# A change to a kernel

A Trainium2 kernel in Tile for eight cores. Each change is traced through the code before it is run; then its result is given, and at the end why.

## The inputs

From the reference program:

~~~python
kernel_name = 'mk_adaln_d1_jaxref_r8_e971c3'
~~~

The reference program's inputs, by name, type and shape, before any split over the cores:

~~~text
L0_attn_x: bfloat16 [1, 2048, 256]
L0_attn_w_qa: bfloat16 [256, 96]
L0_attn_q_a_norm_w: bfloat16 [96]
L0_attn_w_qb: bfloat16 [96, 3072]
L0_attn_w_kva: bfloat16 [256, 128]
L0_attn_kv_a_norm_w: bfloat16 [64]
L0_attn_w_kvb: bfloat16 [64, 4096]
L0_attn_w_o: bfloat16 [2048, 256]
L0_ffn_w_gate: bfloat16 [256, 8]
L0_ffn_wi_0: bfloat16 [8, 256, 128]
L0_ffn_wi_1: bfloat16 [8, 256, 128]
L0_ffn_wo: bfloat16 [8, 128, 256]
L0_c: bfloat16 [1, 256]
L0_wmod: bfloat16 [256, 1536]
~~~

## The kernel

This version passes the check below.

~~~python
import numpy as np
import ml_dtypes
import concourse.bass as bass
from concourse import mybir
BF = mybir.dt.bfloat16
F32 = mybir.dt.float32
ALU = mybir.AluOpType
ACTF = mybir.ActivationFunctionType
GROUPS = [list(range(8))]
S, D, H, NB = 2048, 256, 16, 16
QL, KL, DN, DR = 96, 64, 128, 64
SCALE = 1.0 / np.sqrt(192.0)
def input_shard_spec():
    ax = ("core_a", "core_b", "hbm")
    return {
        "L0_attn_w_qb": (None, ax),
        "L0_attn_w_kvb": (None, ax),
        "L0_attn_w_o": (ax, None),
    }
def _tables():
    inv = (1.0 / (10000.0 ** (np.arange(0, DR, 2, dtype=np.float32) / DR))).astype(np.float32)
    fr = np.outer(np.arange(S, dtype=np.float32), inv)
    emb = np.concatenate((fr, fr), -1)
    cos, sin = np.cos(emb), np.sin(emb)
    tok = np.concatenate((cos, sin), -1).reshape(2, 8, 8, 16, 128)
    tok = tok.transpose(2, 1, 3, 0, 4).reshape(8, 128, 2, 128)
    tra = np.stack((cos.T, sin.T), 1).reshape(DR, 2, 4, 512).transpose(2, 0, 1, 3)
    tra = np.concatenate((tra, tra), 1)
    con = np.zeros((128, 11, 128), np.float32)
    con[:, 0] = np.eye(128)
    con[:, 1] = np.triu(np.ones((128, 128)))
    con[:, 2] = -1e30 * np.tril(np.ones((128, 128)), -1)
    for e in range(8):
        con[e, 3 + e, :] = 1.0
    b = ml_dtypes.bfloat16
    return tok.astype(b), tra.astype(b), con.astype(b)
def kernel(tc, ins, outs):
    nc = tc.nc
    out = outs[0][0]
    x = ins["L0_attn_x"][0]
    tok_np, tra_np, con_np = _tables()
    tok_d = nc.inline_tensor(tok_np, name="tok_tab")
    tra_d = nc.inline_tensor(tra_np, name="tra_tab")
    con_d = nc.inline_tensor(con_np, name="con_tab")
    with tc.sbuf_pool(name="w", bufs=1) as wp, tc.sbuf_pool(name="a", bufs=2) as ap_, \
            tc.psum_pool(name="ps", bufs=1) as pp:
        def wt(shape, dt=BF, name=None):
            return wp.tile(shape, dt, name=name)
        def mm_ps(shape, dt=F32):
            return pp.tile(shape, dt, name="mm", tag="mm", bufs=2)
        pid = nc.sync.partition_id()
        xv = x.rearrange("(b r p) d -> r b p d", r=8, p=16)
        idt = wt([128, 3, 128], name="idt")
        esel = wt([128, 8, 128], name="esel")
        xt = [wt([128, D], name=f"xt{j}") for j in range(2)]
        cs = wt([128, 2, 128], name="cs")
        cT = wt([128, 2], name="cT")
        wmA = wt([128, 2, 512], name="wmA")
        wmB = wt([128, 2, 1024], name="wmB")
        wcat = wt([128, 2, 288], name="wcat")
        wqb = wt([QL, 384], name="wqb")
        wkvb = wt([KL, 512], name="wkvb")
        wo_a = wt([128, 2, 256], name="wo_a")
        wqn_b = wt([QL, 1], name="wqn_b")
        wkn_b = wt([KL, 1], name="wkn_b")
        wqn = wt([QL, 1], F32, name="wqn")
        wkn = wt([128, 1], F32, name="wkn")
        tra = [wt([128, 2, 512], name=f"tra{j}") for j in range(4)]
        wg = wt([128, 2, 8], name="wg")
        wi0 = [wt([128, 8, 128], name=f"wi0{k}") for k in range(2)]
        wi1 = [wt([128, 8, 128], name=f"wi1{k}") for k in range(2)]
        wo = wt([128, 8, 256], name="wo")
        wm = ins["L0_wmod"][:, :].rearrange("(k p) n -> p k n", p=128)
        nc.scalar.dma_start(out=cT[:], in_=ins["L0_c"][0].rearrange("(k p) -> p k", p=128))
        nc.scalar.dma_start(out=wmA[:], in_=wm[:, :, 0:512])
        nc.sync.dma_start(out=xt[0][:], in_=xv[bass.ds(pid, 1), 0:8])
        nc.sync.dma_start(out=idt[:], in_=con_d[:, 0:3, :])
        nc.sync.dma_start(out=wcat[:, :, 96:224], in_=ins["L0_attn_w_kva"][:, :].rearrange("(k p) n -> p k n", p=128))
        nc.sync.dma_start(out=wcat[:, :, 0:96], in_=ins["L0_attn_w_qa"][:, :].rearrange("(k p) n -> p k n", p=128))
        nc.sync.dma_start(out=cs[:], in_=tok_d[bass.ds(pid, 1)].rearrange("o p j d -> (o p) j d"))
        nc.sync.dma_start(out=xt[1][:], in_=xv[bass.ds(pid, 1), 8:16])
        nc.gpsimd.dma_start(out=wqn_b[:], in_=ins["L0_attn_q_a_norm_w"][:].rearrange("(p o) -> p o", o=1))
        nc.gpsimd.dma_start(out=wkn_b[:], in_=ins["L0_attn_kv_a_norm_w"][:].rearrange("(p o) -> p o", o=1))
        nc.sync.dma_start(out=wqb[:], in_=ins["L0_attn_w_qb"][:, :])
        nc.sync.dma_start(out=wkvb[:], in_=ins["L0_attn_w_kvb"][:, :])
        nc.sync.dma_start(out=tra[0][:], in_=tra_d[0])
        nc.sync.dma_start(out=tra[1][:], in_=tra_d[1])
        nc.sync.dma_start(out=wmB[:], in_=wm[:, :, 512:1536])
        nc.sync.dma_start(out=wo_a[:], in_=ins["L0_attn_w_o"][:, :].rearrange("(h p) n -> p h n", p=128))
        nc.sync.dma_start(out=tra[2][:], in_=tra_d[2])
        def after(dma, dep):
            tc.add_manual_dep(dma.ins, dep.ins.name,
                              mybir.DependencyInfo(mybir.DependencyClass.Sync, mybir.DependencyReason.DATA),
                              reason="bulk load after the gather's operands")
        bulk = [
            (wo[:], ins["L0_ffn_wo"][:, :, :].rearrange("e p n -> p e n")),
            (tra[3][:], tra_d[3]),
            (wg[:], ins["L0_ffn_w_gate"][:, :].rearrange("(k p) n -> p k n", p=128)),
            (wi0[0][:], ins["L0_ffn_wi_0"][:, 0:128, :].rearrange("e p m -> p e m")),
            (wi0[1][:], ins["L0_ffn_wi_0"][:, 128:256, :].rearrange("e p m -> p e m")),
            (wi1[0][:], ins["L0_ffn_wi_1"][:, 0:128, :].rearrange("e p m -> p e m")),
            (wi1[1][:], ins["L0_ffn_wi_1"][:, 128:256, :].rearrange("e p m -> p e m")),
            (esel[:], con_d[:, 3:11, :]),
        ]
        def load_after(dep):
            if bulk:
                dst, src = bulk.pop(0)
                after(nc.sync.dma_start(out=dst, in_=src), dep)
        ident = idt[:, 0]
        tri = idt[:, 1]
        nhalf = wt([128, 2], F32, name="nhalf")
        nc.gpsimd.memset(nhalf[:], -0.5)
        th = wt([128, 2], F32, name="th")
        nc.scalar.activation(out=th[:], in_=cT[:], func=ACTF.Tanh, scale=0.5)
        sc2 = wt([128, 2], F32, name="sc2")
        nc.vector.scalar_tensor_tensor(out=sc2[:], in0=th[:], scalar=1.0, in1=cT[:], op0=ALU.add, op1=ALU.mult)
        sc = wt([128, 2], name="sc")
        nc.vector.tensor_scalar(out=sc[:], in0=sc2[:], scalar1=0.5, scalar2=None, op0=ALU.mult)
        mod = wt([128, 8], F32, name="mod")
        def modcols(wm_, col0, dst):
            ps = mm_ps([128, 4])
            for m in range(4):
                for k in range(2):
                    nc.tensor.matmul(ps[:, m:m + 1], wm_[:, k, col0 + 128 * m:col0 + 128 * m + 128], sc[:, k:k + 1],
                                     start=(k == 0), stop=(k == 1))
            nc.vector.tensor_copy(out=mod[:, dst:dst + 2], in_=ps[:, 0:2])
            nc.vector.tensor_scalar(out=mod[:, dst + 2:dst + 4], in0=ps[:, 2:4], scalar1=1.0, scalar2=None, op0=ALU.add)
        modcols(wmA, 0, 0)
        def rot_cols(dst, src, n):
            d = dst.rearrange("p k (i two) -> p k i two", two=2)
            s = src.rearrange("p k (i two) -> p k i two", two=2)
            nc.gpsimd.tensor_scalar(out=d[:, :, :, 0], in0=s[:, :, :, 1], scalar1=-1.0, scalar2=0.0, op0=ALU.mult, op1=ALU.add)
            nc.gpsimd.tensor_copy(out=d[:, :, :, 1], in_=s[:, :, :, 0])
        rot_cols(wcat[:, :, 224:288], wcat[:, :, 160:224], 64)
        def ln_stats(src, sl, tag):
            st = ap_.tile([128, 6], F32, name="st" + tag)
            nc.vector.bn_stats(out=st[sl], in_=src[sl])
            mv = ap_.tile([128, 2], F32, name="mv" + tag)
            nc.vector.bn_aggr(out=mv[sl], in_=st[sl])
            rs = ap_.tile([128, 1], F32, name="rs" + tag)
            nc.gpsimd.tensor_scalar(out=rs[sl], in0=mv[sl, 1:2], scalar1=1e-5, scalar2=None, op0=ALU.add)
            nc.gpsimd.tensor_tensor(out=rs[sl], in0=rs[sl], in1=nhalf[sl, 0:1], op=ALU.pow)
            return mv, rs
        def ln_apply(src, stats, mi, sl, hT, psum, tag, split):
            mv, rs = stats
            xn = ap_.tile([128, 256], BF, name="xn" + tag)
            nc.vector.tensor_scalar(out=xn[sl], in0=src[sl], scalar1=mv[sl, 0:1], scalar2=rs[sl], op0=ALU.subtract, op1=ALU.mult)
            for k in range(2):
                ps = psum([128, 128], BF)
                nc.tensor.transpose(ps[:, sl], xn[sl, 128 * k:128 * k + 128], idt[sl, 0, sl])
                if k and split:
                    nc.scalar.activation(out=hT[k][:, sl], in_=ps[:, sl], func=ACTF.Identity, scale=mod[:, mi + 3:mi + 4],
                                         bias=mod[:, mi + 1:mi + 2])
                else:
                    nc.vector.tensor_scalar(out=hT[k][:, sl], in0=ps[:, sl], scalar1=mod[:, mi + 2 + k:mi + 3 + k],
                                            scalar2=mod[:, mi + k:mi + k + 1], op0=ALU.mult, op1=ALU.add)
        kq = [wt([128, 8, 256], name=f"kq{j}") for j in range(2)]
        va = [wt([128, 8, 72], name=f"va{j}") for j in range(2)]
        wvo_all = wt([128, 8, 256], name="wvo_all")
        nc.vector.memset(wkn[:], 1.0)
        nc.vector.tensor_copy(out=wkn[0:64], in_=wkn_b[:])
        nc.vector.tensor_copy(out=wqn[:], in_=wqn_b[:])
        ya = [wt([128, n, 256], name=f"ya{n}{k}") for k, n in enumerate((8, 8))]
        o_in = [wt([128, 8, 128], name=f"oin{g}") for g in range(2)]
        mine = [wt([128, 256], name=f"mine{j}") for j in range(2)]
        kt = [wt([128, 128], name=f"kt{j}") for j in range(2)]
        kT = [wt([128, 4, 8, 16], name=f"kT{i}") for i in range(4)]
        wn = wt([96, 128], name="wn")
        wc = wt([96, 2, 64], name="wc")
        wr = wt([96, 2, 64], name="wr")
        def big(shape, dt=F32):
            return pp.tile(shape, dt, name="s", tag="s", bufs=4)
        def warm(n):
            for _ in range(n):
                ps = big([128, 512])
                nc.tensor.matmul(ps[:], ident, tra[0][:, 0], start=True, stop=True)
        def p1_a(j):
            return ln_stats(xt[j], slice(0, 128), "p")
        def p1_b(j, stats):
            hT = [ap_.tile([128, 128], BF, name=f"hT{k}p") for k in range(2)]
            ln_apply(xt[j], stats, 0, slice(0, 128), hT, mm_ps, "p", True)
            return hT
        def p1_c(j, hT):
            y = big([128, 288])
            for k in range(2):
                nc.tensor.matmul(y[:], hT[k][:], wcat[:, k], start=(k == 0), stop=(k == 1))
            ss = ap_.tile([128, 2], F32, name="ss")
            junk = ap_.tile([128, 96], F32, name="junk")
            nc.scalar.activation(out=junk[:], in_=y[:, 0:96], func=ACTF.Square, scale=float(96 ** -0.5), accum_out=ss[:, 0:1])
            nc.scalar.activation(out=junk[:, 0:64], in_=y[:, 96:160], func=ACTF.Square, scale=0.125, accum_out=ss[:, 1:2])
            kr = ap_.tile([128, 128], F32, name="kr")
            nc.vector.tensor_tensor(out=kr[:], in0=y[:, 160:288], in1=cs[:, j], op=ALU.mult)
            nc.vector.tensor_tensor(out=kt[j][:, 64:128], in0=kr[:, 0:64], in1=kr[:, 64:128], op=ALU.add)
            rr = ap_.tile([128, 2], F32, name="rr")
            nc.gpsimd.tensor_scalar(out=rr[:], in0=ss[:], scalar1=1e-6, scalar2=None, op0=ALU.add)
            nc.gpsimd.tensor_tensor(out=rr[:], in0=rr[:], in1=nhalf[:, 0:2], op=ALU.pow)
            return y, rr
        def p1_d(j, y, rr):
            qn = ap_.tile([128, 96], BF, name="qn")
            nc.vector.tensor_scalar(out=kt[j][:, 0:64], in0=y[:, 96:160], scalar1=rr[:, 1:2], scalar2=None, op0=ALU.mult)
            nc.vector.tensor_scalar(out=qn[:], in0=y[:, 0:96], scalar1=rr[:, 0:1], scalar2=None, op0=ALU.mult)
            return qn
        def p1_e(j, qn):
            ps = big([128, 2, 128], BF)
            nc.tensor.transpose(ps[:, 0], kt[j][:], ident)
            nc.tensor.transpose(ps[0:96, 1], qn[:], ident)
            nc.vector.tensor_scalar(out=mine[j][:, 0:128], in0=ps[:, 0], scalar1=wkn[:], scalar2=None, op0=ALU.mult)
            return nc.scalar.activation(out=mine[j][0:96, 128:256], in_=ps[0:96, 1], func=ACTF.Copy, scale=wqn[:])
        cc, sems = None, []
        def send(dst, src, **pat):
            sem = sems.pop(0)
            inc = cc.remote_dma_broadcast_einops(dst, src, remote_sem=sem, **pat)
            cc.wait_inc(sem, inc, acquire=[dst])
        def gather(j):
            send(kq[j][:], mine[j][:], repeat="R p f -> S p R f")
            send(va[j][:, :, 0:64], kt[j][:, 0:64], repeat="R (b p) l -> S (R p) b l", sizes=dict(p=16))
        def kview(i):
            j, c = divmod(i, 2)
            return kq[j][:, :, 0:128].rearrange("q r (b p) -> q b r p", p=16)[:, 4 * c:4 * c + 4]
        def absorb_T():
            ps = mm_ps([128, 4, 128], BF)
            for h in range(2):
                nc.tensor.transpose(ps[:, h, 0:96], wqb[:, 192 * h:192 * h + 128], idt[0:96, 0, 0:96])
                nc.tensor.transpose(ps[:, 2 + h, 0:64], wkvb[:, 256 * h:256 * h + 128], idt[0:64, 0, 0:64])
                nc.tensor.transpose(ps[:, 2 + h, 64:128], wkvb[:, 256 * h + 128:256 * h + 256], idt[0:64, 0, 0:64])
            wT = wt([128, 4, 128], name="wT")
            nc.scalar.copy(out=wT[:, 0:2, 0:96], in_=ps[:, 0:2, 0:96])
            nc.scalar.copy(out=wT[:, 2:4], in_=ps[:, 2:4])
            return wT
        def absorb_mm():
            ps = mm_ps([128, 2, 64])
            for h in range(2):
                nc.tensor.matmul(ps[0:96, h], wT[:, h, 0:96], wT[:, 2 + h, 0:64], start=True, stop=True)
            nc.scalar.copy(out=wn[:], in_=ps[0:96].rearrange("p h n -> p (h n)"))
        wog = wt([128, 8, 256], name="wog")
        ga = wt([128, 256], F32, name="ga")
        gb = wt([128, 256], F32, name="gb")
        def late_weights():
            scb = wt([128, 2, 128], name="scb")
            for k in range(2):
                nc.vector.tensor_copy(out=scb[:, k], in_=sc[:, k:k + 1].broadcast_to([128, 128]))
            modcols(wmB, 256, 4)
            for col0, g, nm in ((0, ga, "ga"), (768, gb, "gb")):
                ps = mm_ps([128, 256])
                for k in range(2):
                    nc.tensor.matmul(ps[:], scb[:, k], wmB[:, k, col0:col0 + 256], start=(k == 0), stop=(k == 1))
                mg = wt([128, 256], F32, name=nm + "m")
                sg = wt([128, 256], F32, name=nm + "s")
                nc.vector.tensor_scalar(out=sg[:], in0=ps[:], scalar1=0.0, scalar2=2.0, op0=ALU.is_ge, op1=ALU.mult)
                nc.vector.tensor_scalar(out=sg[:], in0=sg[:], scalar1=-1.0, scalar2=None, op0=ALU.add)
                nc.vector.tensor_tensor(out=mg[:], in0=ps[:], in1=sg[:], op=ALU.mult)
                nc.vector.scalar_tensor_tensor(out=g[:], in0=mg[:], scalar=0.25, in1=sg[:], op0=ALU.max, op1=ALU.mult)
                yield
            ps = mm_ps([128, 256])
            for h in range(2):
                nc.tensor.matmul(ps[64 * h:64 * h + 64], wT[:, 2 + h, 64:128], wo_a[:, h], start=True, stop=True)
            wkn2 = wt([128, 1], F32, name="wkn2")
            wvo = wt([128, 256], name="wvo")
            nc.vector.tensor_copy(out=wkn2[0:64], in_=wkn_b[:])
            nc.vector.tensor_copy(out=wkn2[64:128], in_=wkn_b[:])
            nc.vector.scalar_tensor_tensor(out=wvo[:], in0=ps[:], scalar=wkn2[:], in1=ga[:], op0=ALU.mult, op1=ALU.mult)
            send(wvo_all[:], wvo[:], repeat="R p f -> S p R f")
            yield
            for e in range(8):
                nc.gpsimd.tensor_tensor(out=wog[:, e], in0=wo[:, e], in1=gb[:], op=ALU.mult)
            yield
        qts = {}
        rcs = wt([128, 4, 2, 4, 1], F32, name="rcs")
        def qproj(i):
            j, c = divmod(i, 2)
            qa = kq[j][0:96, :, 128:256].rearrange("q r (b p) -> q b r p", p=16)[:, 4 * c:4 * c + 4]
            qt = ap_.tile([128, 2, 512], BF, name="qt")
            qts[i] = qt
            t = []
            for k, w in enumerate((wc, wr)):
                ps = mm_ps([128, 512])
                nc.tensor.matmul(ps[:], w[:].rearrange("p h n -> p (h n)"), qa, start=True, stop=True)
                t_ = ap_.tile([128, 512], BF, name=f"t{k}")
                nc.vector.tensor_tensor(out=t_[:], in0=ps[:], in1=tra[i][:, k], op=ALU.mult)
                t.append(t_)
            yield
            pn = mm_ps([128, 512])
            nc.tensor.matmul(pn[:], wn[:], qa, start=True, stop=True)
            for h in range(2):
                if i < 2:
                    nc.scalar.copy(out=qt[0:64, h], in_=pn[64 * h:64 * h + 64])
                else:
                    nc.vector.tensor_copy(out=qt[0:64, h], in_=pn[64 * h:64 * h + 64])
                nc.vector.tensor_tensor(out=qt[64:128, h], in0=t[0][64 * h:64 * h + 64], in1=t[1][64 * h:64 * h + 64], op=ALU.add)
            yield
        okn = wt([1, 8], F32, name="okn")
        def count_safe():
            f = ap_.tile([128, 32], F32, name="f")
            r = rcs[:].rearrange("p i h s o -> p (i h s o)")
            nc.vector.tensor_scalar(out=f[:], in0=r, scalar1=float(np.exp(-60.0)), scalar2=None, op0=ALU.is_ge)
            f2 = ap_.tile([128, 32], F32, name="f2")
            cnt = ap_.tile([128, 1], F32, name="cnt")
            nc.vector.scalar_tensor_tensor(out=f2[:], in0=r, scalar=float(np.exp(50.0)), in1=f[:], op0=ALU.is_le,
                                           op1=ALU.mult, accum_out=cnt[:])
            cntb = ap_.tile([128, 1], BF, name="cntb")
            nc.vector.tensor_copy(out=cntb[:], in_=cnt[:])
            return cntb
        def share_safe(cntb):
            ps = mm_ps([1, 1])
            nc.tensor.matmul(ps[:], cntb[:], ones[:], start=True, stop=True)
            mine_ok = wt([1, 1], F32, name="mine_ok")
            nc.vector.tensor_copy(out=mine_ok[:], in_=ps[:])
            send(okn[:], mine_ok[:], repeat="R p f -> S p (R f)")
        def unsafe_flag():
            tot = ap_.tile([1, 1], F32, name="tot")
            nc.vector.reduce_sum(out=tot[:], in_=okn[:], axis=mybir.AxisListType.X)
            flag = wt([1, 1], mybir.dt.int32, name="flag")
            nc.vector.tensor_scalar(out=flag[:], in0=tot[:], scalar1=float(8 * 128 * 32), scalar2=None, op0=ALU.is_lt)
            return flag
        def exact(i):
            qt = qts[i]
            mx = ap_.tile([128, 8], F32, name="mx")
            for h in range(2):
                for sb in range(4):
                    part = ap_.tile([128, 4], F32, name="part")
                    for c in range(i + 1):
                        nk = 512 if c < i else 128 * sb + 128
                        ps = big([128, 512])
                        nc.tensor.matmul(ps[:, 0:nk], qt[:, h, 128 * sb:128 * sb + 128],
                                         kT[c][:].rearrange("q b r p -> q (b r p)")[:, 0:nk], start=True, stop=c < i)
                        if c == i:
                            nc.tensor.matmul(ps[:, 128 * sb:nk], idt[:, 2], ident, start=False, stop=True)
                        nc.vector.reduce_max(out=part[:, c:c + 1], in_=ps[:, 0:nk], axis=mybir.AxisListType.X)
                    nc.vector.reduce_max(out=mx[:, 4 * h + sb:4 * h + sb + 1], in_=part[:, 0:i + 1], axis=mybir.AxisListType.X)
            ng = ap_.tile([128, 8], BF, name="ng")
            nc.vector.tensor_scalar(out=ng[:], in0=mx[:], scalar1=-1.0, scalar2=None, op0=ALU.mult)
            ps = mm_ps([8, 128], BF)
            nc.tensor.transpose(ps[:], ng[:], ident)
            ngT = ap_.tile([8, 128], BF, name="ngT")
            nc.vector.tensor_copy(out=ngT[:], in_=ps[:])
            o = pp.tile([128, 2, 512], F32, name="o")
            ot = o[:, :, 0:260].rearrange("p h (s l) -> p h s l", l=65)
            for kb in range(4 * i + 4):
                j, b = divmod(kb, 8)
                r = max(0, kb - 4 * i)
                q0 = 128 * r
                kTb = kT[kb // 4][:, kb % 4].rearrange("q r p -> q (r p)")
                p = ap_.tile([128, 2, 512], BF, name="p", bufs=5)
                for h in range(2):
                    s = big([128, 512])
                    nc.tensor.matmul(s[:, q0:512], kTb, qt[:, h, q0:512], start=True, stop=False)
                    if kb >= 4 * i:
                        nc.tensor.matmul(s[:, q0:q0 + 128], ident, idt[:, 2], start=False, stop=False)
                    for sb in range(r, 4):
                        nc.tensor.matmul(s[:, 128 * sb:128 * sb + 128], esel[0:8, 4 * h + sb], ngT[:], start=False, stop=sb == 3)
                    nc.scalar.activation(out=p[:, h, q0:512], in_=s[:, q0:512], func=ACTF.Exp, scale=float(SCALE))
                for h in range(2):
                    for sb in range(r, 4):
                        nc.tensor.matmul(ot[:, h, sb], p[:, h, 128 * sb:128 * sb + 128], va[j][:, b, 0:65],
                                         start=(kb == 0 and sb == 0), stop=(kb == 4 * i + sb), skip_group_check=True)
            on = ap_.tile([128, 4, 128], BF, name="on")
            rc = rcs[:, i]
            nc.vector.reciprocal(out=rc, in_=ot[:, :, :, 64:65])
            nc.vector.tensor_tensor(out=on[:].rearrange("p s (h l) -> p h s l", h=2), in0=ot[:, :, :, 0:64],
                                    in1=rc.broadcast_to([128, 2, 4, 64]), op=ALU.mult)
            dst = o_in[i // 2][64 * (i % 2):64 * (i % 2) + 64]
            send(dst, on[:], rearrange="R (S p) b l -> S (b p) R l", sizes=dict(p=16))
        def attention():
            todo, o = [], {}
            def mask(i, kb, p):
                if i > 1 and kb >= 4 * i:
                    q0 = 128 * (kb - 4 * i)
                    nc.vector.tensor_tensor(out=p[:, :, q0:q0 + 128], in0=p[:, :, q0:q0 + 128],
                                            in1=idt[:, 1:2].broadcast_to([128, 2, 128]), op=ALU.mult)
            def av(i, kb, p):
                j, b = divmod(kb, 8)
                if kb == 0:
                    o[0] = pp.tile([128, 2, 512], F32, name="o")
                    o[1] = ap_.tile([128, 4, 128], BF, name="on")
                ot = o[0][:, :, 0:260].rearrange("p h (s l) -> p h s l", l=65)
                for h in range(2):
                    for sb in range(max(0, kb - 4 * i), 4):
                        nc.tensor.matmul(ot[:, h, sb], p[:, h, 128 * sb:128 * sb + 128], va[j][:, b, 0:65],
                                         start=(kb == 0 and sb == 0), stop=(kb == 4 * i + sb), skip_group_check=True)
                if kb < 4 * i + 2 or kb == 4 * i + 2 and i < 3:
                    return
                on = o[1]
                if i < 3:
                    sb = slice(0, 4)
                else:
                    sb = slice(0, 3) if kb == 4 * i + 2 else slice(3, 4)
                ns = sb.stop - sb.start
                rc = rcs[:, i, :, sb]
                nc.vector.reciprocal(out=rc, in_=ot[:, :, sb, 64:65])
                nc.vector.tensor_tensor(out=on[:, sb].rearrange("p s (h l) -> p h s l", h=2), in0=ot[:, :, sb, 0:64],
                                        in1=rc.broadcast_to([128, 2, ns, 64]), op=ALU.mult)
                if kb < 4 * i + 3:
                    return
                dst = o_in[i // 2][64 * (i % 2):64 * (i % 2) + 64]
                send(dst, on[:], rearrange="R (S p) b l -> S (b p) R l", sizes=dict(p=16))
            for i in range(4):
                for kb in range(4 * i + 4):
                    qt = qts[i]
                    q0 = 128 * max(0, kb - 4 * i)
                    kTb = kT[kb // 4][:, kb % 4].rearrange("q r p -> q (r p)")
                    neg = kb >= 4 * i and i < 2
                    p = ap_.tile([128, 2, 512], BF, name="p", bufs=5)
                    for h in range(2):
                        s = big([128, 512])
                        nc.tensor.matmul(s[:, q0:512], kTb, qt[:, h, q0:512], start=True, stop=not neg)
                        if neg:
                            nc.tensor.matmul(s[:, q0:q0 + 128], ident, idt[:, 2], start=False, stop=True)
                        ex = nc.scalar.activation(out=p[:, h, q0:512], in_=s[:, q0:512], func=ACTF.Exp, scale=float(SCALE))
                    if i:
                        load_after(ex)
                    todo.append((i, kb, p))
                    yield i, kb
                    if len(todo) > 1:
                        mask(*todo[-2])
                    if len(todo) > 2:
                        av(*todo.pop(0))
            mask(*todo[-1])
            while todo:
                av(*todo.pop(0))
        ones = wt([128, 1], name="ones")
        nc.vector.memset(ones[:], 1.0)
        x1s = [wt([128, 256], F32, name=f"x1{g}") for g in range(2)]
        hTs = [[wt([128, 128], name=f"hT{g}{k}") for k in range(2)] for g in range(2)]
        def project(g, sl, tail=False):
            n = sl.stop - sl.start
            tag = f"o{g}{sl.start}"
            psb = big if tail else mm_ps
            oT = ap_.tile([128, 8, n], BF, name="oT" + tag, bufs=1)
            for q in range(2):
                ps = psb([128, 4, n], BF)
                for r in range(4):
                    nc.tensor.transpose(ps[:, r], o_in[g][sl, 4 * q + r], idt[sl, 0, sl])
                if q and tail:
                    nc.scalar.copy(out=oT[:, 4 * q:4 * q + 4], in_=ps[:])
                else:
                    nc.vector.tensor_copy(out=oT[:, 4 * q:4 * q + 4], in_=ps[:])
            yield
            ps = psb([128, 256])
            for r in range(8):
                nc.tensor.matmul(ps[sl], oT[:, r], wvo_all[:, r], start=(r == 0), stop=(r == 7))
            nc.vector.tensor_tensor(out=x1s[g][sl], in0=ps[sl], in1=xt[g][sl], op=ALU.add)
            stats = ln_stats(x1s[g], sl, tag)
            yield
            yield
            yield
            ln_apply(x1s[g], stats, 4, sl, hTs[g], psb, tag, tail)
            yield
        def ffn(g, tail=False, mid=None):
            hT, x1 = hTs[g], x1s[g]
            tag = f"f{g}"
            psb = big if tail else mm_ps
            def small(shape, dt=F32, nm=""):
                return ap_.tile(shape, dt, name=nm + tag, bufs=1)
            def hidden(ww, q):
                hh = psb([128, 4, 128])
                for e in range(4):
                    for k in range(2):
                        nc.tensor.matmul(hh[:, e], ww[k][:, 4 * q + e], hT[k][:], start=(k == 0), stop=(k == 1))
                return hh
            yield
            lg = mm_ps([128, 8])
            for k in range(2):
                nc.tensor.matmul(lg[:], hT[k][:], wg[:, k], start=(k == 0), stop=(k == 1))
            ls = small([128, 8], nm="ls")
            nc.vector.tensor_copy(out=ls[:], in_=lg[:])
            m8 = small([128, 8], nm="m8")
            nc.vector.max(out=m8[:], in_=ls[:])
            ex = small([128, 8], nm="ex")
            nc.vector.tensor_scalar(out=ex[:], in0=ls[:], scalar1=m8[:, 0:1], scalar2=None, op0=ALU.subtract)
            ee = small([128, 8], nm="ee")
            nc.scalar.activation(out=ee[:], in_=ex[:], func=ACTF.Exp)
            gg, gs, gn = small([128, 8], nm="gg"), small([128, 1], nm="gs"), small([128, 8], BF, nm="gn")
            gT = small([8, 128], BF, nm="gT")
            it = small([128, 8, 128], BF, nm="it")
            def gates():
                nc.vector.scalar_tensor_tensor(out=gg[:], in0=ls[:], scalar=m8[:, 1:2], in1=ee[:], op0=ALU.is_ge, op1=ALU.mult, accum_out=gs[:])
                nc.vector.reciprocal(out=gs[:], in_=gs[:])
                nc.vector.tensor_scalar(out=gn[:], in0=gg[:], scalar1=gs[:], scalar2=0.5, op0=ALU.mult, op1=ALU.mult)
            def gatesT():
                ps = mm_ps([8, 128], BF)
                nc.tensor.transpose(ps[:], gn[:], ident)
                nc.vector.tensor_copy(out=gT[:], in_=ps[:])
            def gate_rows(q):
                G = mm_ps([128, 4, 128])
                for e in range(4):
                    nc.tensor.matmul(G[:, e], esel[0:8, 4 * q + e], gT[:], start=True, stop=True)
                return G
            def glu(tt, h0, h1, q):
                aa = ap_.tile([128, 4, 128], BF, name="aa")
                nc.vector.scalar_tensor_tensor(out=aa[:], in0=tt[:], scalar=1.0, in1=h0[:], op0=ALU.add, op1=ALU.mult)
                bb = ap_.tile([128, 4, 128], BF, name="bb")
                nc.vector.tensor_tensor(out=bb[:], in0=aa[:], in1=h1[:], op=ALU.mult)
                return bb
            bb = []
            if tail:
                hs, tt, h1s, bbs = [], [], [], []
                for q in range(2):
                    hs.append((hidden(wi0, q), hidden(wi1, q)))
                    tt_ = ap_.tile([128, 4, 128], BF, name="tt")
                    nc.scalar.activation(out=tt_[:], in_=hs[q][0][:], func=ACTF.Tanh, scale=0.5)
                    tt.append(tt_)
                    h1_ = ap_.tile([128, 4, 128], BF, name="h1")
                    nc.scalar.copy(out=h1_[:], in_=hs[q][1][:])
                    h1s.append(h1_)
                gates()
                bbs.append(glu(tt[0], hs[0][0], h1s[0], 0))
                gatesT()
                if mid:
                    mid()
                Gs = []
                for q in range(2):
                    G = gate_rows(q)
                    g_ = ap_.tile([128, 4, 128], BF, name="Gs")
                    nc.scalar.copy(out=g_[:], in_=G[:])
                    Gs.append(g_)
                bbs.append(glu(tt[1], hs[1][0], h1s[1], 1))
                for q in range(2):
                    nc.vector.tensor_tensor(out=it[:, 4 * q:4 * q + 4], in0=bbs[q][:], in1=Gs[q][:], op=ALU.mult)
            else:
                for q in range(2):
                    h0 = hidden(wi0, q)
                    tt_ = ap_.tile([128, 4, 128], BF, name="tt")
                    nc.scalar.activation(out=tt_[:], in_=h0[:], func=ACTF.Tanh, scale=0.5)
                    if q == 0:
                        gates()
                    yield
                    h1 = hidden(wi1, q)
                    yield
                    bb.append(glu(tt_, h0, h1, q))
                gatesT()
                yield
                for q in range(2):
                    G = gate_rows(q)
                    nc.vector.tensor_tensor(out=it[:, 4 * q:4 * q + 4], in0=bb[q][:], in1=G[:], op=ALU.mult)
                    yield
            ps = psb([128, 256])
            for e in range(8):
                nc.tensor.matmul(ps[:], it[:, e], wog[:, e], start=(e == 0), stop=(e == 7))
            ym = small([128, 256], BF, nm="ym")
            nc.vector.tensor_tensor(out=ym[:], in0=ps[:], in1=x1[:], op=ALU.add)
            for q in range(2 if tail else 1):
                nb = 4 if tail else 8
                rows = slice(64 * q, 64 * q + 16 * nb)
                send(ya[g][:, 4 * q:4 * q + nb], ym[rows], repeat="R (b p) f -> S (R p) b f", sizes=dict(p=16))
                r0 = 1024 * g + 512 * q
                nc.sync.dma_start(out=out[r0:r0 + 128 * nb].rearrange("(b q) d -> q b d", q=128), in_=ya[g][:, 4 * q:4 * q + nb])
            yield
        side = []
        def step():
            while side:
                try:
                    next(side[0])
                    return
                except StopIteration:
                    side.pop(0)
        def drain(g):
            for _ in g:
                pass
        ET = mybir.EngineType
        shared = [t[:] for t in (*kq, *ya, *o_in, wvo_all, okn)] + [t[:, :, 0:64] for t in va]
        with tc.manual_schedule(engines={ET.PE, ET.Activation, ET.DVE, ET.Pool}), \
                tc.collective(replica_groups=GROUPS, shared_outs=shared, sems=13) as cc:
            sems = list(cc.sems)
            st0 = p1_a(0)
            for j in range(2):
                nc.gpsimd.memset(mine[j][96:128, 128:256], 0.0)
                nc.gpsimd.memset(va[j][:, :, 64:65], 1.0)
            h0_ = p1_b(0, st0)
            st1 = p1_a(1)
            y0, rr0 = p1_c(0, h0_)
            warm(4)
            h1_ = p1_b(1, st1)
            qn0 = p1_d(0, y0, rr0)
            p1_e(0, qn0)
            gather(0)
            wT = absorb_T()
            y1, rr1 = p1_c(1, h1_)
            wqbr = wqb[:].rearrange("p (h n) -> p h n", h=2)[:, :, 128:192]
            nc.gpsimd.tensor_copy(out=wc[:], in_=wqbr)
            rot_cols(wr[:], wqbr, 64)
            absorb_mm()
            warm(3)
            nc.scalar.copy(out=kT[0][:], in_=kview(0))
            drain(qproj(0))
            warm(2)
            def second_half():
                qn1 = p1_d(1, y1, rr1)
                yield
                p1_e(1, qn1)
                gather(1)
                nc.vector.tensor_copy(out=kT[1][:], in_=kview(1))
                yield
            def kcopies():
                for i in (2, 3):
                    nc.vector.tensor_copy(out=kT[i][:], in_=kview(i))
                yield
            qp = [None] + [qproj(i) for i in (1, 2, 3)]
            pre = [project(0, slice(0, 128)), project(1, slice(0, 64)), project(1, slice(64, 128), True)]
            side.extend((second_half(), qp[1], qp[2], kcopies(), qp[3], late_weights(), pre[0], ffn(0), pre[1]))
            for i, kb in attention():
                if i == 0 or 1 < kb < 14:
                    step()
                if i == 3 and kb > 12:
                    warm(1)
                if kb == 4 * i + 3 and i < 3:
                    drain(qp[i + 1])
            warm(5)
            while side:
                step()
            for k, _ in enumerate(pre[2]):
                warm((2, 4, 4, 0, 1)[k])
                if k == 1:
                    cntb = count_safe()
                if k == 2:
                    share_safe(cntb)
            flag = []
            drain(ffn(1, True, lambda: flag.append(unsafe_flag())))
        bad = nc.values_load(flag[0][0:1, 0:1], min_val=0, max_val=1)
        with tc.If(bad != 0):
            with tc.collective(replica_groups=GROUPS, shared_outs=[t[:] for t in (*ya, *o_in)], sems=7) as cc:
                sems = list(cc.sems)
                for i in range(4):
                    drain(qproj(i))
                    exact(i)
                for g in range(2):
                    drain(project(g, slice(0, 128)))
                    drain(ffn(g, g == 1))
~~~

## The check

Each version is built for the chip and then run in the instruction-level simulator with its race detector on. The run must end, and the outputs must be finite and agree with the reference within bounds. A version can fail by a data race, a semaphore race, a deadlock, NaN or inf, wrong values, a read of memory that it has not written, or a refusal by the build. The simulator fills memory that was never written with NaN and refuses most reads of bytes that still belong to an earlier tile. Tile gives a tile its slot at its first write; tiles of one tag take their slots in the order in which the code first writes them, while other ready work may be reordered; a deadlock over slots is found when the kernel is built.

## Change 1, to the kernel above

~~~diff
--- before.py
+++ after.py
@@ -289,13 +289,15 @@
                 nc.vector.tensor_tensor(out=qt[64:128, h], in0=t[0][64 * h:64 * h + 64], in1=t[1][64 * h:64 * h + 64], op=ALU.add)
             yield
         okn = wt([1, 8], F32, name="okn")
+        shift = wt([128, 1], F32, name="shift")
+        nc.vector.memset(shift[:], -25.0)
         def count_safe():
             f = ap_.tile([128, 32], F32, name="f")
             r = rcs[:].rearrange("p i h s o -> p (i h s o)")
-            nc.vector.tensor_scalar(out=f[:], in0=r, scalar1=float(np.exp(-60.0)), scalar2=None, op0=ALU.is_ge)
+            nc.vector.tensor_scalar(out=f[:], in0=r, scalar1=float(np.exp(-80.0)), scalar2=None, op0=ALU.is_ge)
             f2 = ap_.tile([128, 32], F32, name="f2")
             cnt = ap_.tile([128, 1], F32, name="cnt")
-            nc.vector.scalar_tensor_tensor(out=f2[:], in0=r, scalar=float(np.exp(50.0)), in1=f[:], op0=ALU.is_le,
+            nc.vector.scalar_tensor_tensor(out=f2[:], in0=r, scalar=float(np.exp(60.0)), in1=f[:], op0=ALU.is_le,
                                            op1=ALU.mult, accum_out=cnt[:])
             cntb = ap_.tile([128, 1], BF, name="cntb")
             nc.vector.tensor_copy(out=cntb[:], in_=cnt[:])
@@ -405,7 +407,8 @@
                         nc.tensor.matmul(s[:, q0:512], kTb, qt[:, h, q0:512], start=True, stop=not neg)
                         if neg:
                             nc.tensor.matmul(s[:, q0:q0 + 128], ident, idt[:, 2], start=False, stop=True)
-                        ex = nc.scalar.activation(out=p[:, h, q0:512], in_=s[:, q0:512], func=ACTF.Exp, scale=float(SCALE))
+                        ex = nc.scalar.activation(out=p[:, h, q0:512], in_=s[:, q0:512], func=ACTF.Exp, scale=float(SCALE),
+                                                  bias=shift[:])
                     if i:
                         load_after(ex)
                     todo.append((i, kb, p))
~~~

### Trace

1. Hunks in order.
 - Hunk 1a: a new `shift` tile from the bufs=1 pool `w`, [128,1] F32, filled with -25.0 by a VectorE memset beside `okn`.
 - Hunk 1b: in `count_safe`, the lower bound on `rcs` goes from exp(-60) to exp(-80) and the upper bound from exp(50) to exp(60).
 - Hunk 2: the Exp in `attention()` gains `bias=shift[:]`. No PSUM tag, semaphore or collective shape changes.

2. Does `shift` exist and hold data before its first read? `nc.vector.memset(shift[:], -25.0)` stands in the body of `kernel`, after `okn` and before `count_safe`. The generator `attention()` runs only at `for i, kb in attention():`, later in the trace. The memset fills all 128 partitions and its one column. The Exp reads exactly those bytes, so Tile records a read-after-write from VectorE to ScalarE and emits the wait. The memset depends on no input, and nothing rewrites `shift`. A cycle through it has no second edge.

3. Is the name or slot shared? `wt` passes `name=name`, so the tag is `shift`. The printed wt names (`okn`, `ones`, `scb`, `rcs`, `flag` and so on) do not include it. The slot is its own, and growth is a few bytes per partition plus padding. The large tiles are `p` 10240 with bufs=5, kq 8192, ya 8192, tra 8192, wi0 with wi1 8192, wmB 4096 and a few more of 4096, far below about 208 KiB.

4. Is the operand legal? The Trainium skill's ScalarE page gives `func(scale * in + bias)` with bias as an immediate or a [128,1] per-partition pointer. Here `s[:, q0:512]` in PSUM and `p[:, h, q0:512]` in SBUF both start at partition 0 with 128 partitions, and `shift` is F32 [128,1]. Partitions agree for every q0 (0, 128, 256, 384). The scale stays a float. The kernel already passes `bias=mod[:, ...]` with Identity.

5. Does the constant cancel? For i=0, kb=0 the tile p becomes exp(SCALE*s - 25). `av` multiplies p by `va[j][:, b, 0:65]`, whose column 64 is ones, so numerator and denominator both carry e^-25. `nc.vector.reciprocal(out=rc, in_=ot[:, :, sb, 64:65])` gives e^25 times the old value, and the product with `ot[..., 0:64]` removes it. Every kb of every i uses the same Exp line, including i=3's split between kb=14 and kb=15, so no accumulation mixes shifted and unshifted terms.

6. Can small numbers be lost? e^-25 is about 1.4e-11. bf16 has fp32's exponent range, so relative precision in p is unchanged, and PSUM sums are fp32. Row 0 has one key: with a score near 0 its sum is 1.4e-11 and rc is 7.2e10, both normal.

7. Masked entries: for i<2, `idt[:, 2]` adds -1e30; scaled and shifted by -25 it still gives Exp 0. For i>1, unmasked p is multiplied by 0 or 1 in `mask`. A finite p is required, and the shift moves overflow from a scaled score near 88 to near 113, so the inf times 0 case is further away.

8. Are the new bounds consistent? With r = 1/sum', r >= e^-80 means sum' <= e^80 = 5.5e34, below fp32's 3.4e38. r <= e^60 = 1.1e26 means sum' >= e^-60 = 8.8e-27, well above the smallest normal number. The constant e^-80 = 1.8e-35 is itself a normal fp32. In unshifted terms the sum may lie in [e^-35, e^105] where it was [e^-50, e^60]. Could an ordinary row now fall out low? That needs every score of a row below about -35, and such a row would only send the kernel to the fallback.

9. Is the fallback coherent? `exact` has its own Exp without bias, subtracts row maxima through `ngT`, and computes its own reciprocal. No shifted p reaches it, since it reallocates `p` and `o`. It rewrites `rcs`, but `count_safe` is not called again.

10. Neighbours: the returned `ex` is still the second head's activation, used by `load_after(ex)`. The extra memset on VectorE sits between independent setup work. `count_safe` still counts 32 per partition against 8*128*32.

11. Weighing: the riskiest new access is the Exp's read of `shift`, closed by the full memset and Tile's dependency. The numerical change cancels at `rc.broadcast_to`. No fault was found; the forecast is that the version passes.

Verdict before the run: it passes the check (chance of passing: 95 in 100).

### Result

The version passed the check.

## Why change 1 passed

A near version produced NaN or inf:

~~~text
concourse.bass_interp.WorkerFailure: Worker process crashed during simulation: 1 (exit code 1), 2 (exit code 1), 3 (exit code 1), 4 (exit code 1), 5 (exit code 1), 6 (exit code 1), 7 (exit code 1), 8 (exit code 1)
Worker 1 raised bass_rust.NonfiniteError: dt.float32@s_341_set:[[512, 128], [1, 512]]_acted has 57408 nonfinite elements, 87.59765625%
(The other workers' errors are in this exception's `raised`, and on stderr.)
~~~

From that version to this one:

~~~diff
--- before.py
+++ after.py
@@ -289,14 +289,14 @@
                 nc.vector.tensor_tensor(out=qt[64:128, h], in0=t[0][64 * h:64 * h + 64], in1=t[1][64 * h:64 * h + 64], op=ALU.add)
             yield
-        bt = wt([128, 1], F32, name='bt')
-        nc.vector.memset(bt[:], 120.0)
         okn = wt([1, 8], F32, name="okn")
+        shift = wt([128, 1], F32, name="shift")
+        nc.vector.memset(shift[:], -25.0)
         def count_safe():
             f = ap_.tile([128, 32], F32, name="f")
             r = rcs[:].rearrange("p i h s o -> p (i h s o)")
-            nc.vector.tensor_scalar(out=f[:], in0=r, scalar1=float(np.exp(-60.0)), scalar2=None, op0=ALU.is_ge)
+            nc.vector.tensor_scalar(out=f[:], in0=r, scalar1=float(np.exp(-80.0)), scalar2=None, op0=ALU.is_ge)
             f2 = ap_.tile([128, 32], F32, name="f2")
             cnt = ap_.tile([128, 1], F32, name="cnt")
-            nc.vector.scalar_tensor_tensor(out=f2[:], in0=r, scalar=float(np.exp(50.0)), in1=f[:], op0=ALU.is_le,
+            nc.vector.scalar_tensor_tensor(out=f2[:], in0=r, scalar=float(np.exp(60.0)), in1=f[:], op0=ALU.is_le,
                                            op1=ALU.mult, accum_out=cnt[:])
             cntb = ap_.tile([128, 1], BF, name="cntb")
@@ -408,5 +408,6 @@
                         if neg:
                             nc.tensor.matmul(s[:, q0:q0 + 128], ident, idt[:, 2], start=False, stop=True)
-                        ex = nc.scalar.activation(out=p[:, h, q0:512], in_=s[:, q0:512], func=ACTF.Exp, scale=float(SCALE), bias=bt[:])
+                        ex = nc.scalar.activation(out=p[:, h, q0:512], in_=s[:, q0:512], func=ACTF.Exp, scale=float(SCALE),
+                                                  bias=shift[:])
                     if i:
                         load_after(ex)
~~~

The easiest place to break was the exponent's range. Each Exp in `attention()` now computes exp(SCALE*s + bias), and fp32 overflows above an exponent of about 88. With `nc.vector.memset(shift[:], -25.0)` the ceiling on the scaled score rises to about 113, so the change moves away from overflow.

The other end holds too. A row sum is scaled by e^-25, about 1.4e-11, which bf16 and fp32 both represent normally. The denominator, summed from the same p through the ones column in `va[j][:, b, 0:65]`, carries the same factor, so `reciprocal` and the product that follows cancel it. The bounds in `count_safe` are widened around values that stay normal.

The near version filled `bt` with 120.0. An unmasked score near 0 then gives e^120, beyond fp32's 3.4e38. Its message names the activated tile `s_341_set`, [512, 128] by [1, 512], with 57408 nonfinite elements of 65536. The remaining 8128 equal 128*127/2, the strictly lower triangle of one 128 by 128 block: the entries that `idt[:, 2]` sends to -1e30 at the full-width diagonal block of i=0, kb=0. Every unmasked entry overflowed. The rule is fp32 range under `func(scale * in + bias)`, which the ScalarE page states.

On a chip. No chip run of this version is shown, and a pass in the simulator leaves that open.

The trace in hindsight. The forecast was right. Steps 5 to 7 decided it: the factor cancels, small values stay normal, and overflow recedes from 88 to 113. Step 3 says "kq 8192, ya 8192, tra 8192, wi0 with wi1 8192"; recounted per partition in bf16, two kq of 8*256 give 8192, two ya 8192, four tra of 2*512 give 8192, but wi0 and wi1 are four tiles of 2048 bytes, 8192, so these hold; "a few more of 4096" fits `wo`, `wog` and `wvo_all`. Step 8's "[e^-35, e^105]" and "[e^-50, e^60]" follow from the reciprocal bounds. The pass settles the legality of the pointer bias for Exp in the simulator; the fallback arm's values were not shown separately.

To carry over. When a constant bias is added inside an Exp whose result is normalised later, check that numerator and denominator both carry it, that the largest exponent the Exp computes stays below about 88, entries masked only after the Exp included, and that any range test on the reciprocal moves consistently with it.
